# A change to a kernel

A Trainium2 kernel in raw Bass. Each change is traced through the code before it is run; then its result is given, and at the end why.

## The inputs

From the reference program:

~~~python
kernel_name = 'mk_macaron_d1_jaxref_r4_77af8a'
~~~

The reference program's inputs, by name, type and shape:

~~~text
L0_attn_hidden_states: float32 [8, 512, 256]
L0_attn_Wq: float32 [256, 256]
L0_attn_bq: float32 [256]
L0_attn_Wk: float32 [256, 256]
L0_attn_bk: float32 [256]
L0_attn_Wv: float32 [256, 256]
L0_attn_bv: float32 [256]
L0_attn_Wo: float32 [256, 256]
L0_attn_bo: float32 [256]
L0_attn_pos_bias: float32 [16, 128, 128]
L0_ffn_macro_w: float32 [256, 4]
L0_ffn_micro_w: float32 [4, 256, 2]
L0_ffn_gate_w: float32 [8, 256, 512]
L0_ffn_up_w: float32 [8, 256, 512]
L0_ffn_down_w: float32 [8, 512, 256]
~~~

## The kernel

This version passes the check below. Parts that the changes do not touch are left out, as marked.

~~~python
import concourse.bass as bass
from concourse import mybir
from contextlib import ExitStack
F32 = mybir.dt.float32
I32 = mybir.dt.int32
F16 = mybir.dt.float16
ALU = mybir.AluOpType
ACT = mybir.ActivationFunctionType
AX = mybir.AxisListType
P = 128
B, S, D = 8, 512, 256
T = B * S
NT = T // P
TB = S // P
DC = D // P
F = 512
FC = F // P
G, E = 4, 2
NEXP = G * E
NS = NT + G - 1
NR = G + NEXP
# ... lines 22 to 25 left out
W, STRIDE = 128, 64
# ... lines 27 to 33 left out
HS = 2 * HD
NB = 4
# ... lines 36 to 62 left out
def macaron_kernel(nc, x_in, Wq, bq, Wk, bk, Wv, bv, Wo, bo, pos_bias, macro_w, micro_w, gate_w, up_w, down_w, out):
    ctx = ExitStack()
    with ctx:
        def sb(name, shape, dt=F32):
            return ctx.enter_context(nc.sbuf_tensor(name, shape, dt))
        def sem(name):
            return ctx.enter_context(nc.semaphore(name))
# ... lines 70 to 86 left out
        ident = sb("ident", [P, P])
# ... lines 88 to 97 left out
        wr = sb("wr", [P, DC, NR])
        stage = sb("stage", [P, TB, RW])
        stage_i = stage[:].bitcast(I32)
        def rows_in(r, v):
            return v[:, bass.ds(r * TB, TB), :] if type(r) is not int else v[:, r * TB:(r + 1) * TB, :]
# ... lines 103 to 107 left out
        ex = sb("ex", [P, TB, NR])
        sg = sb("sg", [P, TB, NR])
# ... lines 110 to 122 left out
        place = sb("place", [P, TB, G])
# ... lines 124 to 135 left out
        sl = sb("sl", [P, E, F])
# ... lines 137 to 166 left out
        bv_t, bv_s = part(DC), part(DC, P)
        xb = part(TB, D)
        sbias = part(NB, HQ, W)
        prob = w_all[:, NMAT * CH:(NMAT + AHEAD) * CH].rearrange("p (u h k) -> p u h k", u=NB, h=HQ)
        qs1 = sb("qs1", [P, NPAIR * S // 2])
        qs = tuple(v.bitcast(F16).rearrange("p (a s) -> p a s", a=NPAIR)
                   for v in (part(NPAIR * S // 2), qs1[:]))
        kt = h16[:].rearrange("p e l f -> p (e l f)").rearrange("p (l c s) -> p l c s", l=2, c=DC)
        qt = hb[:].rearrange("p e f -> p (e f)").bitcast(F16).rearrange("p (l c s) -> p l c s", l=2, c=DC)
        va = (part(NWIN, H, HS), sb("va1", [P, NWIN, H, HS])[:])
        pt_s = part(2, HQ * W)
        nmax = part(NB, HQ)
        rsum = part(2, H)
        rinv = part(H)
        rexp = part(H, HD)
        vsum = part(DC * W)
        qkb = sb("qkb", [P, 3, DC])
        inv_count = part(NWIN)
        ct = part(2, DC, W)
        wo_s, bo_s = part(DC, D), part(D)
        assert NGU * CH >= at[0] and at[0] - DC * D - D >= NGU * CH * (G - 1) // G
        ctxt = (sb("ctxt0", [P, DC, S]), sb("ctxt1", [P, DC, S]))
        x16 = ctxt[1][:].rearrange("p c s -> p (c s)").bitcast(F16)[:, 0:2 * D].rearrange("p (l d) -> p l d", l=2)
        xt = ctxt[0][:].rearrange("p c s -> p (c s)").bitcast(F16)[:, 0:2 * 2 * D].rearrange("p (b l c t) -> p b l c t", b=2, l=2, c=DC)
# ... lines 191 to 196 stand in the diff
        norm_step, var_ready, rstd_ready = sem("norm_step"), sem("var_ready"), sem("rstd_ready")
        xa_ready, xnt_psum, xnt_ready = sem("xa_ready"), sem("xnt_psum"), sem("xnt_ready")
        logits_done, ex_ready, route_step = sem("logits_done"), sem("ex_ready"), sem("route_step")
        oh_ready, rank_done, pos_ready = sem("oh_ready"), sem("rank_done"), sem("pos_ready")
        scattered = [sem("scattered1"), sem("scattered2")]
        totals_done, table_step, tables_ready, pads_written = (sem("totals_done"), sem("table_step"),
                                                                 sem("tables_ready"), sem("pads_written"))
        pad_ready = sem("pad_ready")
        xs_loaded, xn_ready, x_high, x_split, x_turned = (sem("xs_loaded"), sem("xn_ready"), sem("x_high"), sem("x_split"),
                                                          sem("x_turned"))
        ew_ready = sem("ew_ready")
        wmax_found, wmax_turned, wmax_diag, wmax_spread = (sem("wmax_found"), sem("wmax_turned"), sem("wmax_diag"),
                                                           sem("wmax_spread"))
        scale_step, scales_ready, w_high, w_low, w_saved = (sem("scale_step"), sem("scales_ready"), sem("w_high"),
                                                            sem("w_low"), sem("w_saved"))
        gu_done, silu_done, h_ready = sem("gu_done"), sem("silu_done"), sem("h_ready")
        h_high, h_split = sem("h_high"), sem("h_split")
        h_turned = [sem("h_turned0"), sem("h_turned1")]
        turn_open = sem("turn_open")
        d_done, y_ready, y_scattered, y_free = sem("d_done"), sem("y_ready"), sem("y_scattered"), sem("y_free")
        aw_loaded, apads_made, nbias_ready, icount_made = (
            sem("aw_loaded"), sem("apads_made"), sem("nbias_ready"), sem("icount_made"))
        xb_loaded, res_loaded = sem("xb_loaded"), sem("res_loaded")
        proj_done, k_ready, q_ready, v_ready = sem("proj_done"), sem("k_ready"), sem("q_ready"), sem("v_ready")
        k_high, q_high, km_loaded, qs_loaded = sem("k_high"), sem("q_high"), sem("km_loaded"), sem("qs_loaded")
        qk_loaded, ratio_ready, root_ready, qk_step, qk_scaled = (sem("qk_loaded"), sem("ratio_ready"), sem("root_ready"),
                                                                  sem("qk_step"), sem("qk_scaled"))
        s_done, sb_ready, p_ready = sem("s_done"), sem("sb_ready"), sem("p_ready")
        pt_psum, pt_ready, pv_done = sem("pt_psum"), sem("pt_ready"), sem("pv_done")
        rinv_ready, rexp_ready, rb_done, vsum_ready, ct_ready = (
            sem("rinv_ready"), sem("rexp_ready"), sem("rb_done"), sem("vsum_ready"), sem("ct_ready"))
        va_shifted, res_biased = sem("va_shifted"), sem("res_biased")
        km_zero = sem("km_zero")
        k_out, q_out, bv_ready, bo_done, bo_ready = sem("k_out"), sem("q_out"), sem("bv_ready"), sem("bo_done"), sem("bo_ready")
        stats_ready, p_norm_step, p_route_step = sem("stats_ready"), sem("p_norm_step"), sem("p_route_step")
# ... lines 232 to 237 stand in the diff
            return b * 2 + (B - 2) if type(b) is not int or b > 1 else B + b
        def route_use(b):
            return b * 2 + (B + 3) if type(b) is not int or b < B - 2 else 2 * B + b
        def head(u, h):
            q = u % NQ
            return 8 * (q // 2) + q % 2 + 2 * h
        def by_pairs(v, m, a):
            return v.rearrange("p (a m b e i) -> p m a e b i", a=2, m=DC, b=2, e=2)[:, m, a]
        def in_pairs(v, m, a):
            return v[:, m * P:(m + 1) * P].rearrange("p (a e b i) -> p a e b i", a=2, e=2, b=2)[:, a]
        def bc(v, axis, shape):
            return v.unsqueeze(axis).to_broadcast(shape)
        class Chain:
            def __init__(self, eng, name, start):
                self.eng, self.name, self.start, self.n = eng, name, start, 0
            def __call__(self, ins):
                self.n += 1
                ins.then_inc(self.name, 1)
                self.eng.wait_ge(self.name, self.start + self.n)
        def flat(v):
            return v.rearrange("p a d -> p (a d)")
        PREP_AT = dict(stats0=-5, stats1=-4, norm=-4, norm0=-2, norm1=-1, turn_prep0=1, copy_prep0=1, turn_prep1=2,
                       copy_prep1=2, k0a=3, k0b=4, high_k0=4, low_k0=5, k1a=5, k1b=6, high_k1=6, low_k1=7, q0a=7, q0b=8,
                       high_q0=8, low_q0=9, q1a=9, q1b=10, high_q1=10, low_q1=11, v0=15, copy_v0=15, v1=16, copy_v1=16,
                       v2=17, copy_v2=17, v3=18, copy_v3=18)
        PREP_FIRST = dict(stats0=0, stats1=0, norm=0, norm0=2, norm1=3, turn_prep0=4, copy_prep0=4, turn_prep1=5, copy_prep1=5,
                          k0a=6, k0b=7, high_k0=7, low_k0=8, k1a=8, k1b=9, high_k1=9, low_k1=10, q0a=10, q0b=11, high_q0=11,
                          low_q0=12, q1a=12, q1b=13, high_q1=13, low_q1=14, v0=15, copy_v0=15, v1=16, copy_v1=16, v2=17,
# ... lines 266 to 277 stand in the diff
                for name, u in (ROUTE_LAST if owner == B - 1 else ROUTE_AT).items():
                    SIDE[owner * UNITS + u].append((name, owner))
            if owner < B - 1:
                for name, u in (PREP_AT if owner else PREP_FIRST).items():
                    SIDE[owner * UNITS + u].append((name, owner))
        def steps(unit):
            return SIDE[unit] if unit >= 0 else ()
        def ahead(b, u, last):
            if u + 2 < UNITS:
                return b, u + 2
            return None if last else (b + 1, u + 2 - UNITS)
        def all_batches(batch):
            for b in range(B):
                batch(b, b % 2, b == 0, b == B - 1)
        def tile_loop(eng, step, first_=1, end=NS // 2 - 1):
            with eng.Fori(first_, end) as i:
                for par in range(2):
                    step(i * 2 + par, par)
        def which(k):
            return 2 if k >= NGU else k % 2
        def beside(r):
            of = LOOK if r in LOOK else SPLIT
            n = NMAT // len(of)
            k = of.index(r) * n
            return range(k, k + n // 3), range(k + n // 3, k + n)
        block = ctx.enter_context(nc.Block())
        @block.sync
        def _(sp):
            def load_x(r, par):
                sp.dma_start(rows_in(r, tiles)[:, :, 0:D], x_in[bass.ds(r, 1)].rearrange("a (t p) d -> p (a t) d", p=P)
                             if type(r) is not int else x_in[r].rearrange("(t p) d -> p t d", p=P)).then_inc(x_loaded[par], 16)
            load_x(0, 0)
            load_x(1, 1)
            sp.dma_start(wr[:, :, 0:G], macro_w.rearrange("(c p) g -> p c g", p=P)).then_inc(wr_loaded, 16)
            for g in range(G):
                sp.dma_start(wr[:, :, G + E * g:G + E * g + E],
# ... lines 314 to 318 left out
            for e in range(NEXP):
                for k, w, chunks in ((2 * e, gate_w, DC), (2 * e + 1, up_w, DC), (NGU + e, down_w, FC)):
                    sp.dma_start(w32(k).rearrange("p (c n) -> p c n", c=chunks),
# ... lines 322 to 334 left out
            def ffn(n):
# ... lines 336 to 344 left out
                def load(j):
                    at_ = tile_start[0:1, bass.ds(j, 1)] if type(j) is not int else tile_start[0:1, j:j + 1]
                    row = sp.value_load(at_, min_val=0, max_val=SPARE)
                    dst = tiles[:, j, :] if type(j) is int else flat(tiles[:, bass.ds(j, 1), :])
# ... lines 349 to 353 left out
                def turn_x(j, par):
                    sp.wait_ge(x_split, j + (t0 + 1))
                    sp.sem_inc(turn_open, 1)
                    if type(j) is not int or t0 + j >= 2:
# ... lines 358 to 361 left out
                def turn_h(j, par, e):
                    sp.wait_ge(h_split, j * E + (t0 * E + e + 1))
                    sp.sem_inc(turn_open, 1)
                    if type(j) is not int or t0 + j >= 2:
# ... lines 366 to 372 left out
                def step(j, par, saving=False):
                    turn_h(j, par, 0)
                    if type(j) is not int or j + LOADS_AHEAD < NS:
                        load_after(j + LOADS_AHEAD)
                    if type(j) is not int or j + 2 < NS:
                        turn_x(j + 2, par)
                    turn_h(j, par, 1)
                    if saving:
                        save(j - 2)
# ... lines 382 to 398 left out
            def rows_of(b):
                if type(b) is int:
# ... lines 401 to 469 left out
        def _(pool):
            for v, c in ((ident, 0.0), (tri, 1.0), (ones, 1.0), (mhalf, -0.5), (pads, 0.0), (seen, 0.0)):
# ... lines 472 to 481 left out
            pool.affine_select(out=ident[:], in_=ident[:], compare_op=ALU.not_equal, fill=1.0, base=0,
# ... lines 483 to 597 left out
            def find_place(a, step):
                pool.wait_ge(placed, a + 1 + OPEN)
                step(pool.tensor_tensor(place[:], place[:], oh[:], ALU.mult))
                step(pool.tensor_tensor(halves[:], place[:, :, 0:G // 2], place[:, :, G // 2:G], ALU.add))
# ... lines 602 to 607 left out
            def side(s, b, par):
# ... lines 609 to 614 left out
                if s == "r_norm":
                    tok = token_no[:, bass.ds((b - 1) * TB, TB)] if type(b) is not int else token_no[:, (b - 1) * TB:b * TB]
                    norm(route_use(b - 1), stage[:, :, C_MEAN], stage[:, :, C_RSTD])
                    pool.tensor_copy(stage_i[:, :, C_TOK], tok).then_inc(tok_put, 1)
                if s == "choose0":
                    held[0] = choose(b - 1)
                if s in ("choose0", "choose1"):
                    held[1] = next(held[0])
                if s == "place":
# ... lines 624 to 626 left out
            def scatter_rows(b):
                pool.wait_ge(tok_put, b)
                scatter(b + (B - 1), route_use(b - 1), stage, B, scattered[1])
# ... lines 630 to 647 left out
                        side(s, owner, owner % 2)
            pool.tensor_tensor(minus_one[:], mhalf[:], mhalf[:], ALU.add).then_inc(minus_made, 1)
            pool.memset(topk_eps[:], TOPK_EPS).then_inc(minus_made, 1)
            pool.wait_ge(minus_made, 2)
            all_batches(batch)
            expand(B - 1, 1, NWIN - 1)
            accumulate(B - 1, 1, NWIN - 2)
            accumulate(B - 1, 1, NWIN - 1)
            scatter_rows(B - 1)
            power(route_use(B - 1), ln_t[:, 5, :], ln_t[:, 4, :], B + 1)
            scatter(2 * B - 1, route_use(B - 1), stage, B, scattered[1])
            ffn(1, out)
        @block.scalar
        def _(act):
            def high(k):
                if k >= AHEAD:
                    act.wait_ge(w_low, k - AHEAD + 1)
                i = which(k)
                nc.scalar.activation(w_part(k, 0), w32(k), ACT.Copy, scale=w_scale[:, i:i + 1]).then_inc(w_high, 1)
            def copy_xnt(k, dst=xnt, chunks=range(DC)):
                for c in chunks:
                    act.wait_ge(xnt_psum, k * DC + (c + 1 + OPEN))
                    nc.scalar.copy(dst[:, c, :], bank[6 + c][:]).then_inc(xnt_ready, 1)
            def exp_logits(r, lg):
# ... lines 672 to 677 stand in the diff
                    act.wait_ge(gu_done, j * E + (t0 * E + e + 1))
                    if not first_:
                        act.wait_ge(h_ready, j * E + (t0 * E + e - 1))
                    nc.scalar.activation(sl[:, e], bank[2 * e][:], ACT.Silu, scale=back[:, 0:1]).then_inc(silu_done, 1)
                def high_x(j):
                    act.wait_ge(xn_ready, j + (t0 + 1))
                    if type(j) is not int or t0 + j:
                        act.wait_ge(x_turned, j * 16 + t0 * 16)
                    nc.scalar.activation(x16[:, 0], xn[:], ACT.Copy, scale=X_SCALE).then_inc(x_high, 1)
                def high_h(j, e):
                    act.wait_ge(h_ready, j * E + (t0 * E + e + 1))
                    if type(j) is not int or t0 + j:
                        act.wait_ge(h_turned[e], j * 16 + t0 * 16)
                    nc.scalar.copy(h16[:, e, 0], hb[:, e]).then_inc(h_high, 1)
                def step(j, par):
                    silu(j, 0, type(j) is int and j == 0)
                    high_h(j, 0)
                    if type(j) is not int or j + 2 < NS:
                        high_x(j + 2)
                    silu(j, 1, type(j) is int and j == 0)
                    high_h(j, 1)
                nc.scalar.preload_act_table(ACT.Silu)
                high_x(0)
                high_x(1)
# ... lines 702 to 706 left out
            nc.scalar.preload_act_table(ACT.Exp)
            copy_xnt(0)
            with act.Fori(0, SPLIT[0]) as r:
                exp_logits(r, bank[2])
                copy_xnt(r + 1)
            act.wait_ge(scales_ready, 1)
            for r in SPLIT:
# ... lines 714 to 716 left out
                exp_logits(r, bank[2])
# ... lines 718 to 722 left out
            nc.scalar.preload_act_table(ACT.Exp)
            act.wait_ge(qk_scaled, 2)
            def high_k(b, m):
                act.wait_ge(proj_done, b * NPROJ + (m + 1))
                if m == 0 and (type(b) is not int or b):
                    act.wait_ge(km_loaded, b * (16 * K_COPIES))
                nc.scalar.activation(kt[:, 0, m, :], bank[6 + m][:], ACT.Identity, bias=qkb[:, 1, m:m + 1]).then_inc(k_high, 1)
            def high_q(b, m):
                act.wait_ge(proj_done, b * NPROJ + (DC + m + 1))
                if m == 0 and (type(b) is not int or b):
                    act.wait_ge(qs_loaded, b * (16 * Q_COPIES))
                nc.scalar.activation(qt[:, 0, m, :], bank[6 + m][:], ACT.Identity, bias=qkb[:, 2, m:m + 1]).then_inc(q_high, 1)
            def copy_v(b, par, t):
                def pairs(v):
                    return v.rearrange("p (a e i) -> p a e i", e=2, i=HD)
                act.wait_ge(proj_done, b * NPROJ + (2 * DC + t + 1))
                dst = va[par][:, 2 * t].rearrange("p (a b) (f i) -> p a (b f) i", b=2, i=HD)[:, :, 0:4:3, :]
                nc.scalar.copy(dst, pairs(bank[6 + t % 2][:, 0:D])).then_inc(v_ready, 1)
            def copy_values(b, par, n):
                act.wait_ge(pv_done, b * UNITS + (n + 1) * NQ)
                if n or type(b) is not int or b:
                    act.wait_ge(ct_ready, b * NWIN + n)
                nc.scalar.copy(vsum, bank[4 + (par + n) % 2][:, 0:DC * W]).then_inc(vsum_ready, 1)
            def side(s, b, par):
                first_, last = b == 0, b == B - 1
                if s in ("copy_route0", "copy_route1"):
                    copy_xnt(route_use(b - 1), xnt_r, (int(s[-1]),))
# ... lines 750 to 756 stand in the diff
                    high_k(b + 1, int(s[-1]))
                if s in ("high_q0", "high_q1"):
                    high_q(b + 1, int(s[-1]))
            def batch(b, par, first_, last):
                for u in range(UNITS):
                    n, q = divmod(u, NQ)
                    act.wait_ge(sb_ready, b * UNITS + (u + 1))
                    if u >= NB or not first_:
                        act.wait_ge(pt_psum, b * UNITS + (u - NB + 1))
                    for h in range(HQ):
                        a = nc.scalar.activation(prob[:, u % NB, h], sbias[:, u % NB, h], ACT.Exp,
                                                 bias=nmax[:, u % NB, h:h + 1], scale=-1.0,
                                                 accum_out=rsum[:, (par + n) % 2, head(u, h):head(u, h) + 1])
                    a.then_inc(p_ready, 1)
                    if q == 2:
                        if n:
                            copy_values(b, par, n - 1)
                        elif not first_:
                            copy_values(b - 1, 1 - par, NWIN - 1)
                    for s, owner in steps(b * UNITS + u - 2):
                        side(s, owner, owner % 2)
            copy_xnt(prep_use(0))
            high_k(0, 0)
            high_k(0, 1)
            high_q(0, 0)
            high_q(0, 1)
            act.wait_ge(q_ready, DC)
            for l in range(2):
                act.dma_start(spread[1, l].rearrange("q r n -> (q r) n"), qt[:, l].rearrange("p c s -> p (c s)")).then_inc(q_out, 16)
            act.wait_ge(apads_made, 2)
            for t in range(TB):
                copy_v(0, 0, t)
            act.wait_ge(q_out, 32)
            for t, part_ in enumerate((0, 0, 1)):
                r = 2 * HD * t
                act.dma_start(qs[0][r:r + 2 * HD].rearrange("p (q m) s -> p q (m s)", q=NQ), spread[1, part_].rearrange("q r n -> r q n")).then_inc(qs_loaded, 16)
# ... lines 793 to 799 stand in the diff
            for s in (xnt_psum, s_done, o_done):
                pe.sem_inc(s, OPEN)
            def transpose(dst, src):
                return nc.tensor.transpose(dst, src, ident[:])
            def turn_batch(k, chunks=range(DC)):
                pe.wait_ge(xa_ready, k * TB + TB)
                for c in chunks:
                    for t in range(TB):
                        tr = transpose(bank[6 + c][:, t * P:(t + 1) * P], xa[:, t, c * P:(c + 1) * P])
                    tr.then_inc(xnt_psum, 1)
            def logits(r, k, lg, src=xnt, tiles_of=range(TB)):
                pe.wait_ge(xnt_ready, k * DC + DC)
                for t in tiles_of:
                    for c in range(DC):
                        mm = nc.tensor.matmul(lg[:, t * NR:(t + 1) * NR], src[:, c, t * P:(t + 1) * P], wr[:, c, :],
# ... lines 815 to 820 stand in the diff
                nc.tensor.matmul(rk[:, 0:TB * G], ones[:], seen[:, 0:TB].rearrange("p t g -> p (t g)"),
                                 start=False, stop=True).then_inc(rank_done, 1)
            def ffn(n, tot):
                t0 = n * NS
                nc.tensor.matmul(tot[:, 0:G], ones[:], seen[:, TB], start=True, stop=True).then_inc(totals_done, 1)
                def parts(chunks):
                    return [(hl, hr, c) for hl, hr in ((0, 0), (0, 1), (1, 0)) for c in range(chunks)]
                def gate_up(j, par, g, e):
                    pe.wait_ge(x_turned, j * 16 + (t0 + 1) * 16)
                    if type(j) is not int or j:
                        pe.wait_ge(h_ready, j * E + (t0 * E + e - 1))
                    for w in range(2):
                        for i, (hx, hw, c) in enumerate(parts(DC)):
                            mm = nc.tensor.matmul(bank[2 * e + w][:], xt[:, par, hx, c, :],
                                                  flat(gu16[:, bass.ds(g * E + e, 1), w, hw, c, :]),
                                                  start=(i == 0), stop=(i == 3 * DC - 1))
                    mm.then_inc(gu_done, 1)
                def down(j, par, g, e):
                    pe.wait_ge(h_turned[e], j * 16 + (t0 + 1) * 16)
                    if e == 0:
                        pe.wait_ge(y_ready, j + t0 + OPEN)
                    for i, (hh, hw, f) in enumerate(parts(FC)):
                        mm = nc.tensor.matmul(bank[6][:, 0:D], htt[:, par, e, hh, f, :],
                                              flat(d16[:, bass.ds(g * E + e, 1), hw, f, :]),
                                              start=(e == 0 and i == 0), stop=(e == E - 1 and i == 3 * FC - 1))
                    mm.then_inc(d_done, 1)
                def group(j):
                    at_ = tile_group[0:1, j:j + 1] if type(j) is int else tile_group[0:1, bass.ds(j, 1)]
# ... lines 849 to 853 left out
                def step(j, par):
                    ga = group(j)
                    behind = type(j) is not int or j >= 2
                    gb = group(j - 2) if behind else None
                    gate_up(j, par, ga, 0)
                    if behind:
                        down(j - 2, par, gb, 0)
                    gate_up(j, par, ga, 1)
                    if behind:
                        down(j - 2, par, gb, 1)
# ... lines 864 to 875 left out
            with pe.Fori(0, SPLIT[0]) as r:
                logits(r, r, bank[2])
                turn_batch(r + 1)
                rank(r, bank[3])
            pe.wait_ge(wmax_found, 1)
            nc.tensor.transpose(bank[4][0:NSPAN, 0:P], wm[:], ident[:]).then_inc(wmax_turned, 1)
            pe.wait_ge(wmax_diag, 1)
            nc.tensor.matmul(bank[5][:, 0:NSPAN], ones[0:NSPAN, :], wmt[:, 1:NSPAN + 1], start=True, stop=True).then_inc(wmax_spread, 1)
            with pe.Fori(SPLIT[0], B - 1) as r:
                logits(r, r, bank[2])
                turn_batch(r + 1)
                rank(r, bank[3])
            logits(B - 1, B - 1, bank[2])
            rank(B - 1, bank[3])
            ffn(0, bank[2])
            pe.wait_ge(qk_scaled, 2)
            def project(m, w, chunks=range(DC)):
                for c in chunks:
                    mm = nc.tensor.matmul(bank[6 + m][:], w[:, c, m * P:(m + 1) * P], xnt[:, c, :],
                                          start=(c == 0), stop=(c == DC - 1))
                if c == DC - 1:
                    mm.then_inc(proj_done, 1)
            def project_v(t, ready):
                pe.wait_ge(*ready)
                for c in range(DC):
                    mm = nc.tensor.matmul(bank[6 + t % 2][:, 0:D], xnt[:, c, t * P:(t + 1) * P], wv_s[:, c, :],
                                          start=(c == 0), stop=(c == DC - 1))
                mm.then_inc(proj_done, 1)
            def project_out(b, par, t, ready=None):
# ... lines 905 to 910 left out
                for c in range(DC):
                    mm = nc.tensor.matmul(bank[6 + t % 2][:, 0:D], ctxt[par][:, c, t * P:(t + 1) * P], wo_s[:, c, :],
                                          start=(c == 0), stop=(c == DC - 1))
                mm.then_inc(o_done, 1)
            def scores(b, par, u, early):
# ... lines 916 to 921 left out
                for m in range(DC):
                    mm = nc.tensor.matmul(bank[u % 2][:, 2 * m * W:2 * (m + 1) * W].rearrange("p (h k) -> p h k", h=2),
# ... lines 924 to 926 left out
                mm.then_inc(s_done, 1)
            def turn(b, u, early):
# ... lines 929 to 931 left out
                for h in range(HQ):
                    tr = transpose(bank[2 + u % 2][:, h * W:(h + 1) * W], prob[:, u % NB, h])
                tr.then_inc(pt_psum, 1)
            def values(b, par, u, first_):
# ... lines 936 to 943 left out
                for h in range(HQ):
                    m, odd = divmod(q, 2)
                    mm = nc.tensor.matmul(bank[4 + (par + n) % 2][HS * h:HS * (h + 1), m * W:(m + 1) * W],
                                          va[par][:, n, head(u, h), :], pt_s[:, u % 2, h * W:(h + 1) * W],
                                          start=(odd == 0), stop=(odd == 1))
                mm.then_inc(pv_done, 1)
            def factors(b, par, n):
                pe.wait_ge(rexp_ready, b * NWIN + (n + 1))
                pe.wait_ge(vsum_ready, b * NWIN + (n + 1))
                for m in range(DC):
                    mm = nc.tensor.matmul(bank[4 + (par + n) % 2][:, (DC + m) * W:(DC + m + 1) * W],
                                          rexp[:, m * HC:(m + 1) * HC, :].rearrange("p h i -> p (h i)"), ident[:],
                                          start=True, stop=True)
                mm.then_inc(rb_done, 1)
            def side(s, b, par):
# ... lines 959 to 964 left out
                if s in ("k0a", "k0b", "k1a", "k1b"):
                    c = "ab".index(s[2])
                    pe.wait_ge(xnt_ready, prep_use(b + 1) * DC + (c + 1))
                    project(int(s[1]), wk_s, (c,))
                if s in ("q0a", "q0b", "q1a", "q1b"):
                    m, c = int(s[1]), "ab".index(s[2])
                    pe.wait_ge(k_ready, b * DC + (DC + m + 1))
                    project(m, wq_s, (c,))
                if s in ("v0", "v1", "v2", "v3"):
                    t = int(s[1])
                    if t >= 2:
                        project_v(t, (v_ready, b * TB + (TB + t - 1)))
                    elif first_:
                        project_v(t, (q_ready, b * DC + (DC + t + 1)))
                    else:
                        project_v(t, (res_ready, b * TB + (t - 1 + OPEN)))
                if s in ("o0", "o1", "o2", "o3"):
                    t = int(s[1])
                    if t >= 2:
                        project_out(b - 1, 1 - par, t)
                    elif last:
                        project_out(b - 1, 1 - par, t, ((xnt_ready, route_use(b - 2) * DC + DC), (placed, b - 1 + OPEN))[t])
                    else:
                        project_out(b - 1, 1 - par, t, (q_ready, b * DC + (DC + t + 1)))
                if s in ("turn_route0", "turn_route1"):
                    pe.wait_ge(res_ready, b * TB + OPEN)
# ... lines 991 to 998 stand in the diff
                for u in range(UNITS):
                    if ahead(b, u, last):
                        b2, u2 = ahead(b, u, last)
                        scores(b2, par if u2 > u else 1 - par, u2, False)
                    turn(b, u, first_ and u < 2)
                    if u:
                        values(b, par, u - 1, first_)
                    elif not first_:
                        values(b - 1, 1 - par, UNITS - 1, False)
                    if u % NQ == 3:
                        if u > NQ:
                            factors(b, par, u // NQ - 1)
                        elif not first_:
                            factors(b - 1, 1 - par, NWIN - 1)
                    for s, owner in steps(b * UNITS + u):
                        side(s, owner, owner % 2)
            turn_batch(prep_use(0))
            pe.wait_ge(xnt_ready, prep_use(0) * DC + DC)
            for m in range(DC):
                project(m, wk_s)
            for m in range(DC):
                pe.wait_ge(k_ready, m + 1)
                project(m, wq_s)
            pe.wait_ge(aw_loaded, 16 * ATTN_LOADS)
            pe.wait_ge(apads_made, 2)
            pe.wait_ge(bv_ready, 1)
            for c in range(DC):
                mm = nc.tensor.matmul(bank[5][:, 0:D], bv_s[:, c, :], wo_s[:, c, :], start=(c == 0), stop=(c == DC - 1))
            mm.then_inc(bo_done, 1)
            for t in range(TB):
                project_v(t, (q_ready, t + 1) if t < 2 else (v_ready, t - 1))
            pe.wait_ge(v_ready, TB)
            pe.wait_ge(bo_ready, 1)
            scores(0, 0, 0, True)
            scores(0, 0, 1, True)
            all_batches(batch)
            values(B - 1, 1, UNITS - 1, False)
            factors(B - 1, 1, NWIN - 1)
            for t in range(TB):
# ... lines 1038 to 1044 stand in the diff
        def _(dve):
            for s in (y_ready, res_ready, placed):
                dve.sem_inc(s, OPEN)
            def whole(parts):
                said = None
                for said in parts:
                    pass
                return said
            def norm_stats(k, src, mean, i=None):
                step = Chain(dve, norm_step, k * NORM_STEPS)
                for t in range(0 if i else TB):
                    if t == TB // 2:
                        yield
                    i = nc.vector.bn_stats(stats[:, t, :], src[:, t, 0:D])
                step(i)
                s, d, v, dd, _, var = (ln_t[:, n, :] for n in range(6))
                nc.vector.tensor_tensor(s, stats[:, :, 1], stats[:, :, 4], ALU.add)
                nc.vector.tensor_tensor(d, stats[:, :, 1], stats[:, :, 4], ALU.subtract)
                step(nc.vector.tensor_tensor(v, stats[:, :, 2], stats[:, :, 5], ALU.add))
                nc.vector.tensor_scalar(mean, s, 0.5, None, ALU.mult)
                nc.vector.scalar_tensor_tensor(out=dd, in0=d, scalar=0.25, in1=d, op0=ALU.mult, op1=ALU.mult)
                step(nc.vector.tensor_scalar(v, v, 1.0 / D, LN_EPS, ALU.mult, ALU.add))
                assert step.n == NORM_STEPS
                nc.vector.tensor_tensor(var, v, dd, ALU.add).then_inc(var_ready, 1)
            def normalise(k, src, mean, rstd, half=None):
                dve.wait_ge(rstd_ready, k + 1)
                dve.wait_ge(xnt_psum, k * DC + OPEN)
                for t in range(TB) if half is None else range(half * TB // 2, (half + 1) * TB // 2):
                    nc.vector.tensor_scalar(xa[:, t, :], src[:, t, 0:D], mean[:, t:t + 1], rstd[:, t:t + 1],
# ... lines 1074 to 1082 stand in the diff
                yield
                step(nc.vector.tensor_tensor(eqw[:], eq[:], bc(gweight[:], 1, [P, TB, G]), ALU.mult))
                step(nc.vector.tensor_reduce(first[:], eqw[:], AX.X, ALU.max))
                nc.vector.tensor_tensor(oh[:], eqw[:], bc(first[:], 2, [P, TB, G]), ALU.is_equal).then_inc(oh_made, 1)
                assert step.n == PICK_STEPS
            def tile_stats(k, src, t):
                if t == 0:
                    dve.wait_ge(rstd_ready, k)
                i = nc.vector.bn_stats(stats[:, t, :], src[:, t, 0:D])
                if t == TB - 1:
                    i.then_inc(stats_ready, 1)
            def stats_route(k, st, st_i, tile0):
                tok = token_no[:, bass.ds(tile0, TB)] if type(tile0) is not int else token_no[:, tile0:tile0 + TB]
                nc.vector.tensor_copy(st_i[:, :, C_TOK], tok)
                yield from norm_stats(k, st, st[:, :, C_MEAN])
            def norm_route(k, st, half=None):
# ... lines 1099 to 1106 stand in the diff
                yield step
                step(nc.vector.tensor_tensor(eqw[:], eq[:], bc(gweight[:], 1, [P, TB, G]), ALU.mult))
                step(nc.vector.tensor_reduce(first[:], eqw[:], AX.X, ALU.max))
                nc.vector.tensor_tensor(oh[:], eqw[:], bc(first[:], 2, [P, TB, G]), ALU.is_equal)
                step(nc.vector.tensor_copy(seen[:, 0], seen[:, TB]))
                for t in range(TB):
                    i = nc.vector.tensor_tensor(seen[:, t + 1], seen[:, t], oh[:, t], ALU.add)
                    if t < TB - 1:
                        step(i)
                i.then_inc(oh_ready, 1)
                yield step
                step(nc.vector.tensor_tensor(picked[:], sg[:, :, G:].rearrange("p t (g e) -> p t g e", g=G),
                                             bc(oh[:], 3, [P, TB, G, E]), ALU.mult))
                step(nc.vector.tensor_reduce(u01[:], picked[:].rearrange("p t g e -> p t e g"), AX.X, ALU.add))
                s, d, den, rc = (rs4[:, n, :] for n in range(4))
                nc.vector.tensor_scalar(d, best[:], TOPK_EPS, None, ALU.add)
                step(nc.vector.tensor_tensor(s, u01[:, :, 0], u01[:, :, 1], ALU.add))
                yield step
                step(nc.vector.scalar_tensor_tensor(out=den, in0=s, scalar=TOPK_EPS, in1=d, op0=ALU.add, op1=ALU.mult))
                step(nc.vector.reciprocal(rc, den))
                step(nc.vector.tensor_tensor(s, best[:], rc, ALU.mult))
                step(nc.vector.tensor_tensor(rows[:, :, C_W:C_W + E], u01[:], bc(s, 2, [P, TB, E]), ALU.mult))
                yield step
            def find_place(r, place_no, rk, step):
                dve.wait_ge(rank_done, r + 1)
                step(nc.vector.tensor_tensor(place[:], rk[:, 0:TB * G].rearrange("p (t g) -> p t g", g=G),
                                             bc(gcap[:], 1, [P, TB, G]), ALU.add))
                step(nc.vector.tensor_tensor(place[:], place[:], oh[:], ALU.mult))
                step(nc.vector.tensor_reduce(posf[:], place[:], AX.X, ALU.add))
                assert step.n == ROUTE_STEPS - 1, step.n
                dst = pos[:, place_no] if type(place_no) is int else flat(pos[:, bass.ds(place_no, 1)])
# ... lines 1138 to 1171 left out
            def ffn(n):
                t0 = n * NS
                def of_tile(v, j, lo, hi):
                    if type(j) is int:
                        return v[:, j, lo:hi]
                    return flat(v[:, bass.ds(j, 1), lo:hi])
                def norm_tile(j):
                    dve.wait_ge(xs_loaded, (j + (t0 + 1)) * 16)
                    if type(j) is not int or t0 + j:
# ... lines 1181 to 1187 left out
                def product(j, e):
                    dve.wait_ge(silu_done, j * E + (t0 * E + e + 1))
                    if type(j) is not int or t0 + j:
# ... lines 1191 to 1193 left out
                    nc.vector.scalar_tensor_tensor(out=hb[:, e], in0=bank[2 * e + 1][:], scalar=ew[:, e:e + 1],
                                                   in1=sl[:, e], op0=ALU.mult, op1=ALU.mult).then_inc(h_ready, 1)
                def expert_weights(j):
                    if type(j) is not int or j:
# ... lines 1198 to 1209 left out
                def step(j, par):
                    known = type(j) is int
                    product(j, 0)
                    if not known or j + 2 < NS:
                        norm_tile(j + 2)
                    low_h(j, 0)
                    if not known or j + 2 < NS:
                        low_x(j + 2)
                    product(j, 1)
                    if not known or j + 1 < NS:
                        expert_weights(j + 1)
                    if not known or j >= 2:
                        finish(j - 2)
                    low_h(j, 1)
# ... lines 1224 to 1241 left out
            def scales():
# ... lines 1243 to 1253 left out
                nc.vector.tensor_scalar(wmt[:, 1:NSPAN + 1], ident[0:NSPAN, 0:NSPAN], wmt[:, 0:1], None, ALU.mult).then_inc(wmax_diag, 1)
# ... lines 1255 to 1272 left out
            def route(r, x_count, between=None):
# ... lines 1274 to 1276 left out
                more = type(r) is not int or r < B - 1
# ... lines 1278 to 1327 left out
            def biased(b, u, early=False):
# ... lines 1329 to 1332 left out
                for h in range(HQ):
                    i = nc.vector.tensor_tensor_reduce(out=sbias[:, u % NB, h], in0=bank[u % 2][:, h * W:(h + 1) * W],
                                                       in1=nbias[:, head(u, h)], scale=1.0, scalar=BIG,
# ... lines 1336 to 1368 left out
            def side(s, b, par):
# ... lines 1370 to 1376 left out
                if s in ("r_norm0", "r_norm1"):
                    norm_route(route_use(b - 1), stage, int(s[-1]))
                if s in ("r_stats0", "r_stats1", "r_stats2", "r_stats3"):
                    t = int(s[-1])
                    dve.wait_ge(res_ready, b * TB + (t + 1 - TB) + OPEN)
                    tile_stats(route_use(b - 1), stage, t)
# ... lines 1383 to 1388 left out
                if s == "pick0":
                    picks[0] = pick(b - 1)
                if s in ("pick0", "pick1"):
                    next(picks[0], None)
                if s == "rank_base":
                    dve.wait_ge(rank_done, b + B)
                    nc.vector.tensor_tensor(place[:], bank[7][:, 0:TB * G].rearrange("p (t g) -> p t g", g=G),
# ... lines 1396 to 1434 left out
            normalise(route_use(B - 1), xb, mean_b[:], ln_t[:, 4, :])
# ... lines 1436 to 1462 left out
~~~

## The check

Each version is built for the chip and then run in the instruction-level simulator with its race detector on. The run must end, and the outputs must be finite and agree with the reference within bounds. A version can fail by a data race, a semaphore race, a deadlock, NaN or inf, wrong values, a read of memory that it has not written, or a refusal by the build. The simulator fills memory that was never written with NaN and refuses most reads of bytes that still belong to an earlier tile. The race detector takes semaphore waits and drains, with what follows from them, as order. Queue order serves between TensorE's matmuls and transposes, except in the row-tile case below; on another engine it does not order a compute instruction's write after an earlier compute instruction's read, whatever the distance. It also counts as data races, when nothing orders them, two engines on one PSUM bank and 32-partition quadrant, reads included; two matmuls from different row tiles of one tiling mode into one bank and quadrant; and two Pool instructions in which different Q7 cores both read or both write the same 16 partitions, the cores being counted from each operand's start partition. A wait on an engine's compute instruction covers its earlier compute instructions. Most reads of SBUF or PSUM bytes last written under another tensor's name are refused, padding included.

## Change 1, to the kernel above

~~~diff
--- before.py
+++ after.py
@@ -191,6 +191,7 @@
         htt = qs1[:].bitcast(F16).rearrange("p (b e l f t) -> p b e l f t", b=2, e=E, l=2, f=FC)
         bank = [ctx.enter_context(nc.psum_tensor(f"bank{i}", [P, 512], F32)) for i in range(8)]
         xnt_r = sl
+        ext = sl[0:NR, 0, :]
         const_made, spare_written = sem("const_made"), sem("spare_written")
         x_loaded = [sem("x_loaded0"), sem("x_loaded1")]
         wr_loaded, w_loaded, w_reloaded = sem("wr_loaded"), sem("w_loaded"), sem("w_reloaded")
@@ -232,6 +233,7 @@
         oh_made, placed, tok_put = sem("oh_made"), sem("placed"), sem("tok_put")
         pick_step, minus_made, piece_open = sem("pick_step"), sem("minus_made"), sem("piece_open")
         ctx_zero, acc_done, o_done, res_ready = sem("ctx_zero"), sem("acc_done"), sem("o_done"), sem("res_ready")
+        logits_turned = sem("logits_turned")
         batch_open, unit_open, scatter_open = sem("batch_open"), sem("unit_open"), sem("scatter_open")
         rows_ready = sem("rows_ready")
         def prep_use(b):
@@ -266,12 +268,12 @@
                           copy_v2=17, v3=18, copy_v3=18)
         ROUTE_AT = dict(residual=7, o0=11, o1=12, add0=12, o2=13, add1=13, r_stats0=13, o3=14, add2=14, r_stats1=14, add3=15,
                         r_stats2=15, r_stats3=16, r_norm=16, r_norm0=18, r_norm1=19, turn_route0=20, copy_route0=20,
-                        turn_route1=21, copy_route1=21, logits0=22, logits1=23, logits2=24, logits3=24, exp_logits=24, pick0=25,
+                        turn_route1=21, copy_route1=21, logits0=21, logits1=22, exp_logits=22, turn_logits=24, pick0=25,
                         pick1=26, choose0=26, choose1=27, rank=28, rank_base=29, place=29, scatter=29)
         ROUTE_LAST = dict(residual=6, o0=8, o1=9, add0=9, o2=10, add1=10, r_stats0=10, o3=11, add2=11, r_stats1=11, add3=12,
                           r_stats2=12, r_stats3=13, r_norm=13, residual_next=14, r_norm0=15, r_norm1=16, turn_route0=17,
-                          copy_route0=17, turn_route1=17, copy_route1=17, logits0=18, logits1=18, logits2=19, logits3=19,
-                          exp_logits=19, pick0=20, pick1=21, choose0=21, choose1=22, rank=23, rank_base=24, place=24)
+                          copy_route0=17, turn_route1=17, copy_route1=17, logits0=18, logits1=18,
+                          exp_logits=18, turn_logits=19, pick0=20, pick1=21, choose0=21, choose1=22, rank=23, rank_base=24, place=24)
         SIDE = [[] for _ in range(B * UNITS)]
         for owner in range(B):
             if owner:
@@ -672,6 +674,9 @@
                 act.wait_ge(logits_done, r + 1)
                 nc.scalar.activation(ex[:], lg[:, 0:TB * NR].rearrange("p (t r) -> p t r", r=NR),
                                      ACT.Exp, scale=-1.0).then_inc(ex_ready, 1)
+            def exp_spread(r, lg):
+                act.wait_ge(logits_done, r + 1)
+                nc.scalar.activation(ext, lg[0:NR, :], ACT.Exp, scale=-1.0).then_inc(ex_ready, 1)
             def ffn(n):
                 t0 = n * NS
                 def silu(j, e, first_=False):
@@ -750,7 +755,7 @@
                 if s in ("copy_v0", "copy_v1", "copy_v2", "copy_v3"):
                     copy_v(b + 1, 1 - par, int(s[-1]))
                 if s == "exp_logits":
-                    exp_logits(b + (B - 1), bank[7])
+                    exp_spread(b + (B - 1), bank[7])
                 if s in ("copy_prep0", "copy_prep1"):
                     copy_xnt(prep_use(b + 1), xnt, (int(s[-1]),))
                 if s in ("high_k0", "high_k1"):
@@ -793,7 +798,7 @@
             all_batches(batch)
             copy_values(B - 1, 1, NWIN - 1)
             copy_xnt(route_use(B - 1), xnt_r)
-            exp_logits(2 * B - 1, bank[7])
+            exp_spread(2 * B - 1, bank[7])
             ffn(1)
         @block.tensor
         def _(pe):
@@ -815,6 +820,17 @@
                                               start=(c == 0), stop=(c == DC - 1))
                 if t == TB - 1:
                     mm.then_inc(logits_done, 1)
+            def spread_logits(k, lg, chunks=range(DC)):
+                for c in chunks:
+                    pe.wait_ge(xnt_ready, k * DC + (c + 1))
+                    mm = nc.tensor.matmul(lg[0:NR, :], wr[:, c, :], xnt_r[:, c, :], start=(c == 0), stop=(c == DC - 1))
+                if c == DC - 1:
+                    mm.then_inc(logits_done, 1)
+            def turn_logits(r, lg):
+                pe.wait_ge(ex_ready, r + 1)
+                for t in range(TB):
+                    tr = nc.tensor.transpose(lg[:, t * NR:(t + 1) * NR], ext[:, t * P:(t + 1) * P], ident[0:NR, 0:NR])
+                tr.then_inc(logits_turned, 1)
             def rank(r, rk):
                 pe.wait_ge(oh_ready, r + 1)
                 nc.tensor.matmul(rk[:, 0:TB * G], tri[:], oh[:].rearrange("p t g -> p (t g)"), start=True, stop=False)
@@ -991,8 +1007,10 @@
                     if not last:
                         pe.wait_ge(v_ready, b * TB + 2 * TB)
                     turn_batch(route_use(b - 1), (int(s[-1]),))
-                if s in ("logits0", "logits1", "logits2", "logits3"):
-                    logits(b + (B - 1), route_use(b - 1), bank[7], xnt_r, (int(s[-1]),))
+                if s in ("logits0", "logits1"):
+                    spread_logits(route_use(b - 1), bank[7], (int(s[-1]),))
+                if s == "turn_logits":
+                    turn_logits(b + (B - 1), bank[7])
                 if s == "rank":
                     rank(b + (B - 1), bank[7])
             def batch(b, par, first_, last):
@@ -1038,7 +1056,8 @@
                 project_out(B - 1, 1, t, ((xnt_ready, route_use(B - 2) * DC + DC), (placed, B - 1 + OPEN), None, None)[t])
             pe.wait_ge(res_ready, B * TB + OPEN)
             turn_batch(route_use(B - 1))
-            logits(2 * B - 1, route_use(B - 1), bank[7], xnt_r)
+            spread_logits(route_use(B - 1), bank[7])
+            turn_logits(2 * B - 1, bank[7])
             rank(2 * B - 1, bank[6])
             ffn(1, bank[7])
         @block.vector
@@ -1074,9 +1093,9 @@
                                             ALU.subtract, ALU.mult).then_inc(xa_ready, 1)
             def pick(a):
                 step = Chain(dve, pick_step, a * PICK_STEPS)
-                dve.wait_ge(ex_ready, a + (B + 1))
+                dve.wait_ge(logits_turned, a + 1)
                 dve.wait_ge(pos_ready, a + B)
-                step(nc.vector.tensor_scalar(ex[:], ex[:], 1.0, None, ALU.add))
+                step(nc.vector.tensor_scalar(ex[:], bank[7][:, 0:TB * NR].rearrange("p (t r) -> p t r", r=NR), 1.0, None, ALU.add))
                 step(nc.vector.reciprocal(sg[:], ex[:]))
                 step(nc.vector.tensor_reduce(best[:], sg[:, :, 0:G], AX.X, ALU.max))
                 step(nc.vector.tensor_tensor(eq[:], sg[:, :, 0:G], bc(best[:], 2, [P, TB, G]), ALU.is_ge))
@@ -1099,8 +1118,12 @@
                 normalise(k, st, st[:, :, C_MEAN], st[:, :, C_RSTD], half)
             def choose(r, rows, k=None):
                 step = Chain(dve, route_step, (r if k is None else k) * ROUTE_STEPS)
-                dve.wait_ge(ex_ready, r + 1)
-                step(nc.vector.tensor_scalar(ex[:], ex[:], 1.0, None, ALU.add))
+                if k is None:
+                    dve.wait_ge(ex_ready, r + 1)
+                else:
+                    dve.wait_ge(logits_turned, B)
+                step(nc.vector.tensor_scalar(ex[:], ex[:] if k is None else bank[7][:, 0:TB * NR].rearrange("p (t r) -> p t r", r=NR),
+                                             1.0, None, ALU.add))
                 step(nc.vector.reciprocal(sg[:], ex[:]))
                 step(nc.vector.tensor_reduce(best[:], sg[:, :, 0:G], AX.X, ALU.max))
                 step(nc.vector.tensor_tensor(eq[:], sg[:, :, 0:G], bc(best[:], 2, [P, TB, G]), ALU.is_ge))
~~~

### Trace

1. Hunks in order:
 - `ext = sl[0:NR, 0, :]`: a [12, 512] view of `sl`, which is also `xnt_r`.
 - New semaphore `logits_turned`.
 - ROUTE_AT: logits0/1 at units 21/22, exp_logits at 22, turn_logits at 24. ROUTE_LAST: 18, 18, 18, 19.
 - `exp_spread`: ScalarE reads `bank[7][0:12, :]`, writes `ext`, increments `ex_ready`.
 - ScalarE `side` and tail call `exp_spread` in place of `exp_logits`.
 - `spread_logits`: per chunk c, a matmul into `bank[7][0:12, :]` after `xnt_ready >= k*DC + c + 1`. `turn_logits`: four transposes of `ext` into `bank[7][:, t*12:(t+1)*12]`.
 - TensorE `side` and tail call these.
 - `pick` and the tail form of `choose` wait on `logits_turned` and read bank 7 instead of `ex`.

2. Shapes. NR = G + NEXP = 4 + 8 = 12. `wr[:, c, :]` is [128, 12] and `xnt_r[:, c, :]` is [128, 512], so the product is [12, 512] fp32, exactly one 2 KiB bank. Each transpose takes [12, 128] with `ident[0:NR, 0:NR]` and gives [128, 12]; four of them fill 48 columns. The VectorE `tensor_scalar` has one PSUM tensor input, which is legal, and ScalarE may read PSUM and write SBUF. No illegal operand appears.

3. Does `ext` overwrite something still wanted? It covers partitions 0..11 of `sl[:, 0]`, which is chunk 0 of `xnt_r`. `exp_spread` waits on `logits_done`, attached to the chunk 1 matmul, and the Trainium skill's TensorE page says matmuls complete in program order. Both reads of `xnt_r` are therefore over. The next `copy_xnt` into `xnt_r` waits on an `xnt_psum` increment from a turn issued on TensorE after `turn_logits`, so the transposes that read `ext` are covered. This overlay is ordered.

4. Semaphore counts. `turn_logits` increments once per owner b = 1..7, and `pick(a)` with a = b-1 waits for a+1: 1 for b = 1, 4 for b = 4, 7 for b = 7. The tail adds the eighth, and `choose` waits for B = 8. `turn_logits(b + (B-1))` waits for `ex_ready >= b + B`: 9 for b = 1, after 8 phase-one increments and the first `exp_spread`; the tail's r = 15 waits for 16. The counts agree.

5. Who else uses bank 7 when `spread_logits` starts? `turn_batch(k, chunks)` transposes into `bank[6 + c]`, and chunk 1 lands in bank 7. `copy_xnt` reads it back on ScalarE: `nc.scalar.copy(dst[:, c, :], bank[6 + c][:])`. So bank 7 is not free until the c = 1 copy is finished. The removed `logits` waited `pe.wait_ge(xnt_ready, k * DC + DC)`, both copies, before its first write of bank 7. The new code begins with c = 0, `pe.wait_ge(xnt_ready, k * DC + (c + 1))`, which is `k*DC + 1`, only the copy of bank 6.

6. Hand run, owner b = 1, k = route_use(0) = 0*2 + 8 + 3 = 11. At unit 20 TensorE turns chunk 0 into bank 6. At unit 21 the side list holds, in order, turn_route1, copy_route1, logits0. TensorE issues four transposes into bank 7, the last incrementing `xnt_psum`, and then comes to logits0 with a wait for `xnt_ready >= 23`.
 ScalarE runs its sides two units late: `steps(b * UNITS + u - 2)`. At its unit 22 it does copy_route0, which takes `xnt_ready` to 23. At its unit 23 it does copy_route1, which reads all of bank 7 and takes it to 24.
 As soon as 23 is reached, TensorE may write `lg[0:NR, :]`, partitions 0..11 of all 512 columns of bank 7. ScalarE meanwhile still has the whole of unit 23's work, `act.wait_ge(sb_ready, ...)` and the exponentials, before its read of bank 7.

7. Could something else order the two? The copy waits on `xnt_psum` at k*DC + 2 + OPEN, given by the last chunk 1 transpose; that precedes the logits matmul and says nothing about the latter. Between turn_route1 and logits0 in the unit 21 list there is no other TensorE step: the PREP_AT steps end at unit 18, and those with negative units are stats and norm steps, not TensorE turns. The matmul's operand `xnt_r[:, 0, :]` depends only on the first copy. Nothing orders the write after the read.

8. Would TensorE stop for ever at the unit 21 wait? ScalarE's unit 22 needs scores of unit 22, issued by TensorE at unit 20, and `pt_psum` of an earlier unit. It reaches copy_route0, so the wait ends. No deadlock precedes the conflict.

9. Middle and last trips. For b = 4, k = 17, the wait is for 35 while copy_route1 gives 36: the same gap. For b = 7 under ROUTE_LAST, turn_route1 is at 17 and logits0 at 18; the wait again is for the first copy only. In the tail, `turn_batch(route_use(B - 1))` is followed by `spread_logits` over both chunks, and the c = 0 matmul may write bank 7 beside the second `copy_xnt` read. The fault stands at every use.

10. Consequence in data. The matmul with `start=True` replaces partitions 0..11 of the transposed chunk 1 before it is copied, so chunk 1 of `xnt_r` would hold logits in 12 partitions. The PSUM page also calls a TensorE write beside a ScalarE read in one bank and quadrant a collision.

11. Remaining places. `turn_logits` writes bank 7 after `ex_ready`, hence after `exp_spread` read it. `pick` reads after the last transpose's increment. `rank` writes bank 7 only after `oh_ready`, which follows VectorE's pick steps; the Pool lines of that chain are partly left out. None adds an earlier fault.

12. Weighing: the unordered TensorE write and ScalarE read of bank 7, quadrant 0, exists in the program's ordering whatever the schedule, and is first met at unit 21 of owner 1. Wrong routing values would follow from it, but the detector should report the access pair first. The forecast is a data race on bank 7 between the chunk 0 logits matmul and the chunk 1 copy.

Verdict before the run: it fails with a data race (chance of passing: 4 in 100).

### Result

The version failed with a data race.

~~~text
PsumBankConflict: PSUM bank conflict (core 0): PE WRITE(bank7) and the earlier Activation READ(bank7) both use PSUM bank 7, partitions 0-31, and nothing orders them: the earlier instruction is Activation instruction #480 and engine PE is only synchronized with Activation instructions through #475.
Prior Instruction I-3229 : ACT TensorCopy wait:S[xnt_psum]>=25 out=[dt.float32@sl_set+512:[[1024, 128], [1, 512]]] in=[dt.float32@bank7_set:[[512, 128], [1, 512]]]  update:S[xnt_ready]++1
Current Instruction I-7706 :  PE Matmult wait:S[xnt_ready]>=23 out=[dt.float32@bank7_set:[[512, 12], [1, 512]]] in=[dt.float32@sl_set:[[1024, 128], [1, 512]], dt.float32@wr_set:[[24, 128], [1, 12]]] start_tensor_calc=True stop_tensor_calc=False tile_size=(128, 32) tile_position=(0, 0) 
  F
~~~

## Trying a fix

Steps 5 and 6 found this fault. PE Matmult I-7706, waiting for `xnt_ready` >= 23, is the chunk 0 `spread_logits` write; ACT TensorCopy I-3229, waiting for `xnt_psum` >= 25, is the chunk 1 copy. The bank is bank 7, partitions 0-31.

~~~diff
--- before.py
+++ after.py
@@ -823,5 +823,5 @@
             def spread_logits(k, lg, chunks=range(DC)):
                 for c in chunks:
-                    pe.wait_ge(xnt_ready, k * DC + (c + 1))
+                    pe.wait_ge(xnt_ready, k * DC + DC)
                     mm = nc.tensor.matmul(lg[0:NR, :], wr[:, c, :], xnt_r[:, c, :], start=(c == 0), stop=(c == DC - 1))
                 if c == DC - 1:
~~~

The first matmul into bank 7 now waits for 24 at k = 11, so both copies are over; side and tail calls share the line. The new risk is a deadlock at unit 21: `copy_route1` runs in ScalarE unit 23, whose scores TensorE issues in unit 21 before its side list, so the wait should end. Left-out VectorE lines and later accesses to bank 7 leave some doubt. Chance of passing: 85 in 100.

The patched version passed the check.

The pass confirms that a wait for both copies orders the chunk 0 matmul into bank 7, in the loop and the tail, and that no deadlock follows; the patched version was not run on a chip. It cures the fault. The chunk 0 matmul can no longer start beside `copy_route1`; the matmuls split by chunk, the wide product and the turn of `ext` stay. The printed code shows no other place to mend.

## Why change 1 failed

A wait that covers a matmul's operand need not cover its destination: the matmul must also be ordered, by that wait or by another order, after the other engines' earlier accesses to the bank and quadrant that it writes. In the kernel before the change, `logits` kept this rule with `pe.wait_ge(xnt_ready, k * DC + DC)`, ahead of its first write of bank 7.

The PSUM page of the Trainium skill says that a TensorE write beside a ScalarE read of one bank and quadrant raises an error, and that the read mostly gets wrong data; a matmul landing before the copy also replaces 12 partitions of chunk 1. So the results on a chip can be wrong too.

The trace in hindsight. The forecast was right, and steps 5 to 7 decided it. The first pair reported is owner 1's, as step 6 ran it. Step 4's counts recompute: 8 phase-one increments, 7 in the loop and 1 in the tail give `ex_ready` 16. Step 8 leans partly on the left-out `biased` lines, and step 11 says that its Pool chain is partly left out; the patched version leaves those orders as they were, and its check passed. The tail race of step 9 was not reported separately, as the run stopped earlier; the patched line serves that call too.

To carry over. When a wait for all chunk copies is split into one wait per chunk, check that the first matmul is still ordered, by its wait or otherwise, after every earlier access of another engine to the destination PSUM bank and quadrant, not only after the copy that produces the operand.
